# Cosine-attention block, then multi-head attention with a top-two expert layer

A Trainium2 kernel in raw Bass, and a series of changes to it. Each change is traced through the code, then its result is given.

`split_weights` cuts each fp32 weight that it is given into a high part and a remainder, `cosine_block` writes `x1_rows`, and `expert_block` applies sixteen-head attention and eight experts to it, batch by batch. In the attention, the sync queue loads each head's stacked bf16 parts into one of four slots of `q_stack` and `k_stack`; the tensor engine forms scores and the vector engine takes their maxima. The gpsimd engine splits each negated maximum into `neg_hi` and `neg_lo` and copies them into rows 96 and 97 of the head's slot, so that the transposed scores reach the scalar engine's `Exp` already shifted. The engines are ordered by semaphores: `Signal.at` gives a wait target of `b * per + more + n` plus a credit, which stands for uses before the first and has to be raised at the start. Two-deep buffers such as `f32`, `vh` and `neg_hi` are reused when the count for the use two steps earlier has arrived.

## The inputs

The reference program's inputs, by name, type and shape:

~~~text
L0_attn_x: float32 [4, 1024, 256]
L0_attn_Wq: float32 [256, 256]
L0_attn_bq: float32 [256]
L0_attn_Wk: float32 [256, 256]
L0_attn_bk: float32 [256]
L0_attn_Wv: float32 [256, 256]
L0_attn_bv: float32 [256]
L0_attn_W1: float32 [256, 256]
L0_attn_b1: float32 [256]
L0_attn_W2: float32 [1024, 256]
L0_attn_b2: float32 [1024]
L0_attn_W3: float32 [256, 1024]
L0_attn_b3: float32 [256]
L0_ffn_Wq: float32 [256, 256]
L0_ffn_Wk: float32 [256, 256]
L0_ffn_Wv: float32 [256, 256]
L0_ffn_Wo: float32 [256, 256]
L0_ffn_g1: float32 [256]
L0_ffn_b1: float32 [256]
L0_ffn_g2: float32 [256]
L0_ffn_b2: float32 [256]
L0_ffn_Wg: float32 [256, 8]
L0_ffn_W1: float32 [8, 256, 128]
L0_ffn_W2: float32 [8, 128, 256]
~~~

## The kernel

This version passes the check below. Parts that the changes do not touch are left out, as marked.

~~~python
from contextlib import ExitStack
import concourse.bass as bass
from concourse import mybir
ACT = mybir.ActivationFunctionType
ALU = mybir.AluOpType
AX = mybir.AxisListType
F32 = mybir.dt.float32
F32R = mybir.dt.float32r
BF16 = mybir.dt.bfloat16
U32 = mybir.dt.uint32
P = 128
B, S, D = 4, 1024, 256
HID = 1024
NH, DK = 16, 16
NE, EH = 8, 128
T = S // P
K = D // P
HALF = 512
C = S // HALF
TH = T // C
M2 = HID // P
LN_EPS = 1e-5
NORM_FLOOR = 1e-24
PARTS = 3
STACK = 6 * DK
SHIFT_ROWS = 2
HPI = 4
VW = 32
LAST_M = 9
class Signal:
    def __init__(self, ctx, nc, name, per, credit=0):
        self.sem, self.per, self.credit = nc.alloc_semaphore(name), per, credit
    def at(self, b, n, more=0):
        n += self.credit
        assert n > 0
        return b * self.per + more + n
def split_weights(nc, ident, mhalf, sources):
    with ExitStack() as ctx:
        stages = [ctx.enter_context(nc.sbuf_tensor(f"stage_{hi.name}", list(dram.shape), F32))
                  for dram, hi, lo in sources]
        loaded = [nc.alloc_semaphore(f"loaded_{hi.name}") for _, hi, _ in sources]
        hi_done = nc.alloc_semaphore(f"hi_done_from_{sources[0][1].name}")
        zeroed = nc.alloc_semaphore(f"ident_zeroed_{sources[0][1].name}")
        block = ctx.enter_context(nc.Block())
        @block.sync
        def _(sp):
            for (dram, hi, lo), stage, sem in zip(sources, stages, loaded):
                sp.dma_start(stage[:], dram).then_inc(sem, 16)
        @block.gpsimd
        def _(pool):
            if ident is not None:
                pool.memset(mhalf[:, :], -0.5)
                pool.memset(ident[:, :], 0.0).then_inc(zeroed, 1)
                pool.wait_ge(zeroed, 1)
                pool.affine_select(out=ident[:, :], in_=ident[:, :], compare_op=ALU.not_equal, fill=1.0,
                                   base=0, pattern=[[-1, P]], channel_multiplier=1)
        @block.scalar
        def _(act):
            for (dram, hi, lo), stage, sem in zip(sources, stages, loaded):
                act.wait_ge(sem, 16)
                act.activation(hi[:], stage[:], ACT.Copy).then_inc(hi_done, 1)
        @block.vector
        def _(dve):
            for n, ((dram, hi, lo), stage) in enumerate(zip(sources, stages)):
                dve.wait_ge(hi_done, n + 1)
                dve.tensor_tensor(lo[:], stage[:], hi[:].bitcast(F32), ALU.subtract)
class LayerNorm:
    def __init__(self, ctx, nc, name, mhalf):
        self.stats = ctx.enter_context(nc.sbuf_tensor(f"{name}_stats", [P, T, 6], F32))
        self.mean_var = ctx.enter_context(nc.sbuf_tensor(f"{name}_mean_var", [P, T, 2], F32))
        self.var_eps = ctx.enter_context(nc.sbuf_tensor(f"{name}_var_eps", [P, T], F32))
        self.rstd = ctx.enter_context(nc.sbuf_tensor(f"{name}_rstd", [P, T], F32))
        self.mhalf = mhalf
        self.stats_done = Signal(ctx, nc, f"{name}_stats_done", T)
        self.stats_seen = nc.alloc_semaphore(f"{name}_stats_seen")
        self.moments_done = Signal(ctx, nc, f"{name}_moments_done", T)
        self.eps_added = Signal(ctx, nc, f"{name}_eps_added", C)
        self.rstd_ready = Signal(ctx, nc, f"{name}_rstd_ready", C)
    def tile_stats(self, dve, b, t, src):
        dve.bn_stats(self.stats[:, t, :], src).then_inc(self.stats_done.sem, 1)
    def half_moments(self, dve, b, c):
        dve.wait_ge(self.stats_done.sem, self.stats_done.at(b, TH * c + TH))
        dve.sem_inc(self.stats_seen, 1)
        for t in range(TH * c, TH * c + TH):
            dve.bn_aggr(self.mean_var[:, t, :], self.stats[:, t, :]).then_inc(self.moments_done.sem, 1)
# ... lines 86 to 88 left out
    def half_rstd(self, pool, b, c):
        pool.wait_ge(self.eps_added.sem, self.eps_added.at(b, c + 1))
        half = slice(TH * c, TH * c + TH)
        pool.tensor_tensor(self.rstd[:, half], self.var_eps[:, half], self.mhalf[:, 0:TH],
                           ALU.pow).then_inc(self.rstd_ready.sem, 1)
    def wait_rstd(self, eng, b, c):
        eng.wait_ge(self.rstd_ready.sem, self.rstd_ready.at(b, c + 1))
# ... lines 96 to 102 left out
def cosine_block(nc, outer, ident, mhalf, x, x1, weights, b_qk, b_v, b_1, b_2, b_3):
    wqk, wv, w1, w2, w3 = weights
    with ExitStack() as ctx:
        def sb(name, shape, dt=F32):
            return ctx.enter_context(nc.sbuf_tensor(name, shape, dt))
        def signal(name, per, credit=0):
            return Signal(ctx, nc, name, per, credit)
        def pair(name, shape):
            return sb(f"{name}_hi", shape, F32R), sb(f"{name}_lo", shape, F32R)
# ... lines 112 to 135 left out
        banks = ctx.enter_context(nc.psum_tensor("banks", [P, 8, HALF], F32))
        X, Y = 0, 4
        ln_in = LayerNorm(ctx, nc, "ln_in", mhalf)
        ln_out = LayerNorm(ctx, nc, "ln_out", mhalf)
        consts = nc.alloc_semaphore("consts_loaded")
        ones_set = nc.alloc_semaphore("v_ones_set")
# ... lines 142 to 161 left out
        NF = 2 * (T + K + M2)
        tile_ready = signal("tile_ready", NF)
        f32_done = signal("f32_done", NF, NF)
        hi_done = signal("hi_done", NF)
        lo_done = signal("lo_done", NF, 2)
        o_ready = signal("o_ready", T)
# ... lines 168 to 176 left out
        CUT_P = [0, T]
# ... lines 178 to 187 left out
        x1b = x1.rearrange("b (t p) d -> b p t d", p=P)
        block = ctx.enter_context(nc.Block())
        @block.sync
        def _(sp):
            for dst, src in ((bqk_row[:, 0:D], b_qk[0]), (bqk_row[:, D:2 * D], b_qk[1]), (bv_row[:, 0, :], b_v),
                             (bv_row[:, 1, :], b_v), (b3_row[:, :], b_3)):
                sp.dma_start(dst, src.to_broadcast([P, D])).then_inc(consts, 16)
            sp.dma_start(b1_col[:, :], b_1).then_inc(consts, 16)
            sp.dma_start(b2_col[:, :], b_2).then_inc(consts, 16)
            def load_x(b):
                for c in range(C):
                    sp.dma_start(x_in[:, TH * c:TH * c + TH, :], xb[b, :, TH * c:TH * c + TH, :])\
                        .then_inc(x_loaded[c].sem, 16)
            def batch(b, last):
                if not last:
                    sp.wait_ge(x_normed.sem, x_normed.at(b, T))
                    load_x(b + 1)
                sp.wait_ge(qkT_ready.sem, qkT_ready.at(b, 4 * K))
                sp.dma_start(x_res, xb[b]).then_inc(xres_loaded.sem, 16)
                for c in range(C):
                    sp.wait_ge(x1_done.sem, x1_done.at(b, TH * c + TH))
                    sp.dma_start(x1b[b, :, TH * c:TH * c + TH, :], tok[:, TH * c:TH * c + TH, :])\
                        .then_inc(x1_stored[c].sem, 16)
            load_x(0)
            with sp.Fori(0, B - 1) as b:
                batch(b, False)
            batch(B - 1, True)
            for c in range(C):
                sp.wait_ge(x1_stored[c].sem, x1_stored[c].at(B - 1, 16))
        @block.gpsimd
        def _(pool):
            for part, value in zip(v, (1.0, 0.0)):
                pool.memset(part[:, :, D:D + 2].bitcast(F32), value).then_inc(ones_set, 1)
            def batch(b, last):
                for c in range(C):
                    pool.wait_ge(floored.sem, floored.at(b, c + 1))
                    half = slice(TH * c, TH * c + TH)
                    pool.tensor_tensor(rnorm[:, half, :], ssq_floor[:, half, :],
                                       mhalf[:, 0:2 * TH].rearrange("p (t u) -> p t u", u=2),
                                       ALU.pow).then_inc(rnorm_ready.sem, 1)
                if not last:
                    for c in range(C):
                        ln_in.half_rstd(pool, b + 1, c)
                for c in range(C):
                    ln_out.half_rstd(pool, b, c)
            for c in range(C):
                ln_in.half_rstd(pool, 0, c)
            with pool.Fori(0, B - 1) as b:
                batch(b, False)
            batch(B - 1, True)
        @block.scalar
        def _(act):
            for sig in (squared,):
                act.sem_inc(sig.sem, sig.credit)
            act.sem_inc(f32_done.sem, f32_done.credit)
            act.wait_ge(consts, 16 * 7)
            def cut_hi(b, n, hi):
                act.wait_ge(f32_done.sem, f32_done.at(b, n + 1))
                act.activation(hi, f32[:, n % 2, :], ACT.Copy).then_inc(hi_done.sem, 1)
            def make(b, n, func, **kw):
                act.wait_ge(tile_ready.sem, tile_ready.at(b, n + 1))
# ... lines 249 to 302 left out
        def _(dve):
            for sig in (lo_done, h3_biased):
                dve.sem_inc(sig.sem, sig.credit)
            for sig in x1_stored:
                dve.sem_inc(sig.sem, sig.credit)
            dve.wait_ge(consts, 16 * 7)
            def cut_lo(b, n, hi, lo):
                dve.wait_ge(hi_done.sem, hi_done.at(b, n + 1))
                dve.tensor_tensor(lo, f32[:, n % 2, :], hi.bitcast(F32), ALU.subtract).then_inc(lo_done.sem, 1)
            def attention_rows(b, c):
                for t in range(TH * c, TH * c + TH):
# ... lines 314 to 544 left out
def expert_block(nc, ident, mhalf, x1, out, weights, wg_in, cols):
    wqk, wv, wo, w1, w2 = weights
    with ExitStack() as ctx:
        def sb(name, shape, dt=F32):
            return ctx.enter_context(nc.sbuf_tensor(name, shape, dt))
        def signal(name, per, credit=0):
            return Signal(ctx, nc, name, per, credit)
        def pair(name, shape):
            return sb(f"{name}_hi", shape, F32R), sb(f"{name}_lo", shape, F32R)
# ... lines 554 to 562 left out
        parts = sb("parts", [P, 2, PARTS, HALF], BF16)
        q_stack = sb("q_stack", [P, HPI, S], BF16)
        k_stack = sb("k_stack", [P, HPI, S], BF16)
        probs = sb("probs", [P, 4 * 4, HALF])
# ... lines 567 to 574 left out
        neg = sb("neg", [T, 2, P])
        neg_hi = sb("neg_hi", [T, 2, P], BF16)
        neg_lo = sb("neg_lo", [T, 2, P], BF16)
        wg = sb("wg", [P, K, NE])
# ... lines 579 to 592 left out
        banks = ctx.enter_context(nc.psum_tensor("banks_b", [P, 8, HALF], F32))
        X, Y = 0, 4
        ST, PV = 4, 6
        q_dram = nc.dram_tensor("q_parts", [B, D, PARTS, S], BF16).ap()
        k_dram = nc.dram_tensor("k_parts", [B, D, PARTS, S], BF16).ap()
        o_dram = nc.dram_tensor("o_parts", [B, NH, P, HALF], F32).ap()
# ... lines 599 to 602 left out
        STEPS, STEP_GAP = 19, 6
        NST, NM, NMT = 2 * T, T + 1, NH * (T + 1)
        consts = nc.alloc_semaphore("b_consts_loaded")
        prepared = nc.alloc_semaphore("b_buffers_prepared")
        taken = {eng: nc.alloc_semaphore(f"wait_taken_{eng}") for eng in ("sp", "pool", "dve", "pe")}
# ... lines 608 to 611 left out
        f_done = signal("f_done", 2 * K)
        f_hi = signal("f_hi", 2 * K)
        f_lo = signal("f_lo", 2 * K, 2)
        NQ = 2 * K * C
        qk_ready = signal("b_qk_ready", NQ)
        part1_done = signal("part1_done", NQ)
        rest_done = signal("rest_done", NQ)
        part2_done = signal("part2_done", NQ)
        part3_done = signal("part3_done", NQ)
        parts_stored = [signal(f"parts_stored{n}", 16 * NQ // 2, 16) for n in range(2)]
        v_ready = signal("b_v_ready", T // 2)
        v_copied = signal("v_copied", T // 2)
        vh_ready = signal("vh_ready", NH)
        stack_loaded = [signal(f"stack_loaded{n}", 6 * 16 * NH // HPI) for n in range(HPI)]
        shift_loaded = [signal(f"shift_loaded{n}", 2 * 16 * NH // HPI, 32 * (n >= HPI - 2)) for n in range(HPI)]
        max_ready = signal("max_ready", NMT)
        max_read = signal("max_read", NMT, 2)
        neg_hi_done = signal("neg_hi_done", NH, 2)
        neg_lo_done = signal("neg_lo_done", NH, 2)
        st_ready = signal("st_ready", NH * NST)
        exp_done = signal("exp_done", NH * NST, 2)
        pv_done = signal("pv_done", 4 * NH, 8)
        o_copied = signal("o_copied", NH, 2)
        o_stored = [signal(f"o_stored{n}", 16 * NH // 2, 16) for n in range(2)]
        o_loaded = signal("o_loaded", C * 16 * 8)
        num_summed = signal("num_summed", C)
        den_summed = signal("den_summed", C)
        den_inverted = signal("b_den_inverted", C)
        o_divided = signal("o_divided", C)
# ... lines 641 to 660 left out
        up_hi = signal("up_hi", C * NE)
        up_lo = signal("up_lo", C * NE)
        down_ready = signal("down_ready", T)
        y_done = signal("y_done", T, T)
# ... lines 665 to 670 left out
        def m_index(q):
            return q if q < 2 else q + 1
        RING_0 = 2 * T + 1
        block = ctx.enter_context(nc.Block())
        @block.sync
        def _(sp):
            for n in cols:
                sp.dma_start(col[n][:, :], cols[n]).then_inc(consts, 16)
            sp.dma_start(wg[:, :, :], wg_in.rearrange("(k p) e -> p k e", p=P)).then_inc(consts, 16)
            def load_stack(b, slot, row):
                first = 0
                for part, many in ((0, 3), (1, 2), (2, 1)):
                    rows = slice(first, first + DK * many)
                    sp.dma_start(q_stack[rows, slot, :], q_dram[b, bass.ds(row, DK), part:part + 1, :]
                                 .rearrange("r p s -> p r s").to_broadcast([many, DK, S]))\
                        .then_inc(stack_loaded[slot].sem, 16)
                    sp.dma_start(k_stack[rows, slot, :], k_dram[b, bass.ds(row, DK), 0:many, :]
                                 .rearrange("r p s -> p r s")).then_inc(stack_loaded[slot].sem, 16)
                    first += DK * many
            def heads(b, i, last):
                for j in range(HPI):
                    if not last:
                        sp.wait_ge(st_ready.sem, st_ready.at(b, NST * (j + 1), i * HPI * NST))
                        sp.sem_inc(taken["sp"], 1)
                        load_stack(b, j, i * HPI * DK + (HPI + j) * DK)
                    sp.wait_ge(o_copied.sem, o_copied.at(b, j + 1, i * HPI))
                    sp.sem_inc(taken["sp"], 1)
                    sp.dma_start(o_dram[b, i * HPI + j], o_out[:, j % 2, :]).then_inc(o_stored[j % 2].sem, 16)
            with sp.Fori(0, B) as b:
# ... lines 700 to 703 left out
                for n in range(NQ):
# ... lines 705 to 708 left out
                    if n == 2 * C - 1:
                        for u in range(2):
                            sp.wait_ge(parts_stored[u].sem, parts_stored[u].at(b, 16 * (n + 1) // 2))
                        sp.sem_inc(taken["sp"], 1)
                        for slot in range(HPI):
                            load_stack(b, slot, slot * DK)
                for u in range(2):
                    sp.wait_ge(parts_stored[u].sem, parts_stored[u].at(b, 16 * NQ // 2))
                sp.sem_inc(taken["sp"], 1)
                with sp.Fori(0, NH // HPI - 1) as i:
                    heads(b, i, False)
                heads(b, NH // HPI - 1, True)
                for u in range(2):
                    sp.wait_ge(o_stored[u].sem, o_stored[u].at(b, 16 * NH // 2))
                sp.sem_inc(taken["sp"], 1)
                for c in range(C):
                    if c > 0:
                        sp.wait_ge(oT_lo.sem, oT_lo.at(b, c))
                    for odd in range(2):
                        row = VW * (2 * c + odd)
                        for k in range(K):
                            some = o_dram[b, NH // K * k:NH // K * (k + 1)]
                            sp.dma_start(o_in[:, odd, k, :], some[:, row:row + DK, :]).then_inc(o_loaded.sem, 16)
                            sp.dma_start(o_in[:, 2 + odd, k, :], some[:, row + DK:row + DK + 1, :]
                                         .to_broadcast([NH // K, DK, HALF])).then_inc(o_loaded.sem, 16)
                for c in range(C):
                    sp.wait_ge(cwT_copied.sem, cwT_copied.at(b, c + 1))
                    if c > 0:
                        sp.wait_ge(cw_spread.sem, cw_spread.at(b, c))
                    sp.dma_start(cw_row[0:1, :].rearrange("o (r p) -> o r p", p=P), cwT[:, c, :])\
                        .then_inc(cw_row_loaded.sem, 16)
                for c in range(C):
                    if c > 0:
                        sp.wait_ge(out_done.sem, out_done.at(b, TH * c))
                    sp.dma_start(x_res[:, :, :], x1b[b, :, TH * c:TH * c + TH, :]).then_inc(res_loaded.sem, 16)
                for c in range(C):
                    sp.wait_ge(out_done.sem, out_done.at(b, TH * c + TH))
                    sp.dma_start(outb[b, :, TH * c:TH * c + TH, :], xn[:, TH * c:TH * c + TH, :])\
                        .then_inc(out_stored[c].sem, 16)
            for c in range(C):
                sp.wait_ge(out_stored[c].sem, out_stored[c].at(B - 1, 16))
        @block.gpsimd
        def _(pool):
            for sig in (neg_hi_done, neg_lo_done):
                pool.sem_inc(sig.sem, sig.credit)
            pool.memset(q_stack[96:P, :, :], 0.0).then_inc(prepared, 1)
            pool.memset(k_stack[96:P, :, :], 1.0).then_inc(prepared, 1)
            pool.wait_ge(prepared, 2)
            pool.memset(vh[:, :, :, :], 0.0).then_inc(prepared, 1)
            pool.wait_ge(prepared, 3)
            pool.memset(vh[:, :, :, DK:DK + 1], 1.0).then_inc(prepared, 1)
            pool.iota(lane[:, :, :], [[0, TH], [1, NE]], base=0, channel_multiplier=0,
                      allow_small_or_imprecise_dtypes=True).then_inc(prepared, 1)
            pool.memset(neg_hi[:, :, :], 0.0).then_inc(prepared, 1)
            pool.wait_ge(prepared, 6)
            for slot in range(HPI - 2, HPI):
                for row in (STACK, STACK + 1):
                    pool.dma_start(q_stack[row:row + 1, slot, :].rearrange("o (t p) -> o t p", p=P),
                                   neg_hi[:, slot % 2, :]).then_inc(shift_loaded[slot].sem, 16)
            def negate_max(b, i, j, ring):
                slot = j % HPI
                pool.wait_ge(max_read.sem, max_read.at(b, ring, i * HPI * NM))
                before, turn = (slot + 2) % HPI, (j - 2) // HPI + 1
                pool.wait_ge(shift_loaded[before].sem, shift_loaded[before].at(b, 32 * turn, i * 32))
                pool.sem_inc(taken["pool"], 1)
                pool.tensor_copy(neg_hi[:, j % 2, :], neg[:, j % 2, :]).then_inc(neg_hi_done.sem, 1)
                pool.wait_ge(neg_hi_done.sem, neg_hi_done.at(b, j + 1, i * HPI))
                pool.tensor_tensor(neg_lo[:, j % 2, :], neg[:, j % 2, :], neg_hi[:, j % 2, :],
                                   ALU.subtract).then_inc(neg_lo_done.sem, 1)
                pool.wait_ge(neg_lo_done.sem, neg_lo_done.at(b, j + 1, i * HPI))
                pool.sem_inc(taken["pool"], 1)
                for row, src in ((STACK, neg_hi), (STACK + 1, neg_lo)):
                    pool.dma_start(q_stack[row:row + 1, slot, :].rearrange("o (t p) -> o t p", p=P),
                                   src[:, j % 2, :]).then_inc(shift_loaded[slot].sem, 16)
            def head_values(b, i, j):
                pool.wait_ge(pv_done.sem, pv_done.at(b, 4 * (j - 1), i * HPI * 4))
                pool.sem_inc(taken["pool"], 1)
                first = i * HPI * DK + j * DK
                pool.tensor_copy(vh[:, j % 2, :, 0:DK], v[:, :, bass.ds(first, DK)]).then_inc(vh_ready.sem, 1)
            def heads(b, i, last):
                for j in range(HPI):
                    if not (last and j == HPI - 1):
                        done = RING_0 + NM * j + (3 if not (last and j == HPI - 2) else 1)
                        negate_max(b, i, j + 1, done)
                        head_values(b, i, j + 1)
            with pool.Fori(0, B) as b:
                for c in range(C):
                    ln_z.half_rstd(pool, b, c)
                for c in range(C):
                    ln_a.half_rstd(pool, b, c)
                pool.wait_ge(v_copied.sem, v_copied.at(b, T // 2))
                head_values(b, 0, 0)
                negate_max(b, 0, 0, T + 1)
                with pool.Fori(0, NH // HPI - 1) as i:
                    heads(b, i, False)
                heads(b, NH // HPI - 1, True)
                for c in range(C):
                    ln_m.half_rstd(pool, b, c)
                for c in range(C):
                    pool.wait_ge(cw_row_loaded.sem, cw_row_loaded.at(b, 16 * (c + 1)))
                    if c > 0:
                        pool.wait_ge(up_done.sem, up_done.at(b, NE * c))
                    pool.sem_inc(taken["pool"], 1)
                    pool.partition_broadcast(cw_all, cw_row[0:1, :], channels=P).then_inc(cw_spread.sem, 1)
                for c in range(C):
                    ln_o.half_rstd(pool, b, c)
        @block.scalar
        def _(act):
            for sig in (exp_done, o_copied, *parts_stored, *o_stored):
                act.sem_inc(sig.sem, sig.credit)
            act.wait_ge(consts, 16 * (len(cols) + 1))
            def exponential(b, i, j, n):
                act.wait_ge(st_ready.sem, st_ready.at(b, NST * j + n + 1, i * HPI * NST))
                if n % 4 == 0:
                    act.wait_ge(pv_done.sem, pv_done.at(b, 4 * j + n // 4 - 3, i * HPI * 4))
                act.activation(probs[:, n, :], banks[:, ST + n % 2, :], ACT.Exp).then_inc(exp_done.sem, 1)
            def copy_o(b, i, j):
# ... lines 826 to 828 left out
            def heads(b, i, last):
                for j in range(HPI):
                    for n in range(NST):
                        exponential(b, i, j, n)
                        if n == 4 and j > 0:
                            copy_o(b, i, j - 1)
                copy_o(b, i, HPI - 1)
            with act.Fori(0, B) as b:
                for n in range(2 * K):
                    c, k = divmod(n, K)
                    act.wait_ge(xT_ready.sem, xT_ready.at(b, n + 1))
                    act.wait_ge(f_lo.sem, f_lo.at(b, n - 1))
                    act.activation(f32[:, n % 2, :], banks[:, X + n, :], ACT.Identity, bias=col["b1"][:, k:k + 1],
                                   scale=col["g1"][:, k:k + 1]).then_inc(f_done.sem, 1)
# ... lines 843 to 853 left out
                for n in range(T // 2):
                    act.wait_ge(v_ready.sem, v_ready.at(b, n + 1))
                    act.activation(v[:, 2 * n:2 * n + 2, :], banks[:, X + n, :].rearrange("p (u d) -> p u d", u=2),
                                   ACT.Copy).then_inc(v_copied.sem, 1)
                with act.Fori(0, NH // HPI - 1) as i:
                    heads(b, i, False)
                heads(b, NH // HPI - 1, True)
                for c in range(C):
                    act.wait_ge(o_divided.sem, o_divided.at(b, c + 1))
                    act.activation(oT[0][:, c, :, :], o_in[:, 1, :, :], ACT.Copy).then_inc(oT_hi.sem, 1)
                for c in range(C):
# ... lines 865 to 872 left out
                    if c > 0:
                        act.wait_ge(up_lo.sem, up_lo.at(b, NE * c))
                    act.activation(f32[0:NE, c, :], banks[0:NE, (X, Y)[c] + 2, :], ACT.Copy).then_inc(gT_copied.sem, 1)
                    act.wait_ge(choose.sem, choose.at(b, STEPS * c + STEP_GAP))
                    act.activation(gap_exp[:, TH * c:TH * c + TH], gap[:, TH * c:TH * c + TH], ACT.Exp)\
                        .then_inc(gap_exp_done.sem, 1)
                    for n in range(NE * c, NE * c + NE):
                        act.wait_ge(up_done.sem, up_done.at(b, n + 1))
                        act.activation(hidden[0][:, n % NE, :], f32[:, n % 2, :], ACT.Copy).then_inc(up_hi.sem, 1)
        @block.vector
        def _(dve):
            for sig in (f_lo, max_read, up_done, y_done):
                dve.sem_inc(sig.sem, sig.credit)
            dve.wait_ge(consts, 16 * (len(cols) + 1))
            dve.wait_ge(prepared, 6)
            def negated_maxima(b, i, head, done):
                step = done - 1
                dve.wait_ge(max_ready.sem, max_ready.at(b, done, i * HPI * NM))
                dve.wait_ge(neg_lo_done.sem, neg_lo_done.at(b, head - 1, i * HPI))
                dve.tensor_scalar(neg[:, head % 2, :], banks[0:T, 2 * (step % 2), 0:P], -1.0, None, ALU.mult)\
                    .then_inc(max_read.sem, 1)
            def tile_maximum(b, i, head, q, done):
                step = done - 1
                dve.wait_ge(max_ready.sem, max_ready.at(b, done, i * HPI * NM))
                dve.tensor_reduce(maxima[:, head % 2, q:q + 1], banks[:, 2 * (step % 2):2 * (step % 2) + 2, :],
                                  AX.XY, ALU.max).then_inc(max_read.sem, 1)
            def heads(b, i, last):
                for j in range(HPI):
                    base, more = RING_0 + NM * j, not (last and j >= HPI - 2)
                    for q in range(T):
                        if more:
                            tile_maximum(b, i, j + 2, q, base + m_index(q) + 1)
                        if q == 1 and not (last and j == HPI - 1):
                            negated_maxima(b, i, j + 1, base + (3 if more else 1))
# ... lines 907 to 933 left out
            def expert_input_lo(b, c):
                for k in range(K):
                    dve.wait_ge(xf_hi.sem, xf_hi.at(b, K * c + k + 1))
                    dve.tensor_tensor(xfT[1][:, k, :], xf32[:, k, :], xfT[0][:, k, :].bitcast(F32), ALU.subtract)\
                        .then_inc(xf_lo.sem, 1)
            def choose_experts(b, c):
                half, done = slice(TH * c, TH * c + TH), STEPS * c
                def after(step):
                    dve.wait_ge(choose.sem, choose.at(b, done + step))
                def step(instruction):
                    instruction.then_inc(choose.sem, 1)
                bank = banks[:, X + 3, 0:TH * NE].rearrange("p (t e) -> p t e", e=NE)
                dve.wait_ge(gate_ready.sem, gate_ready.at(b, c + 1))
                step(dve.tensor_copy(gate[:, half, :], bank))
                after(1)
                dve.sem_inc(taken["dve"], 1)
                for t in range(TH * c, TH * c + TH):
                    step(dve.max(top[:, t, :], gate[:, t, :]))
                after(5)
                step(dve.tensor_tensor(gap[:, half], top[:, half, 1], top[:, half, 0], ALU.subtract))
                for t in range(TH * c, TH * c + TH):
                    step(dve.max_index(top_at[:, t, :], top[:, t, :], gate[:, t, :]))
                after(10)
                step(dve.tensor_copy(top_lane[:, half, :], top_at[:, half, 0:2]))
                dve.wait_ge(gap_exp_done.sem, gap_exp_done.at(b, c + 1))
                step(dve.tensor_scalar(gap_sum[:, half], gap_exp[:, half], 1.0, None, ALU.add))
                after(12)
                step(dve.reciprocal(share[:, half, 0], gap_sum[:, half]))
                after(13)
                step(dve.tensor_tensor(share[:, half, 1], gap_exp[:, half], share[:, half, 0], ALU.mult))
# ... lines 964 to 972 left out
            def weights_out(b, c):
                dve.wait_ge(cwT_ready.sem, cwT_ready.at(b, c + 1))
                dve.tensor_copy(cwT[:, c, :], banks[0:TH * NE, X + 3, P:2 * P]).then_inc(cwT_copied.sem, 1)
            def expert_hidden(b, c):
                weights = cw_all.rearrange("p (t e s) -> p t e s", t=TH, e=NE)
                for n in range(NE * c, NE * c + NE):
                    e = n % NE
                    def lo(n):
                        dve.wait_ge(up_hi.sem, up_hi.at(b, n + 1))
                        dve.tensor_tensor(hidden[1][:, n % NE, :], f32[:, n % 2, :], hidden[0][:, n % NE, :]
                                          .bitcast(F32), ALU.subtract).then_inc(up_lo.sem, 1)
                    if e == 0:
                        dve.wait_ge(cw_spread.sem, cw_spread.at(b, c + 1))
                    dve.wait_ge(up_ready.sem, up_ready.at(b, n + 1))
                    if n >= 2:
                        dve.wait_ge(up_lo.sem, up_lo.at(b, n - 1))
                    dve.scalar_tensor_tensor(
                        out=f32[:, n % 2, :].rearrange("p (t s) -> p t s", t=TH),
                        in0=banks[:, X + n % 4, :].rearrange("p (t s) -> p t s", t=TH), scalar=0.0,
                        in1=weights[:, :, e, :], op0=ALU.max, op1=ALU.mult).then_inc(up_done.sem, 1)
                    if e > 0:
                        lo(n - 1)
                lo(NE * c + NE - 1)
            def block_rows(b, tiles):
                for t in tiles:
                    dve.wait_ge(down_ready.sem, down_ready.at(b, t + 1))
                    dve.tensor_tensor(xn[:, t, :], banks[:, Y + t % 4, 0:D], z[:, t, :], ALU.add)\
                        .then_inc(y_done.sem, 1)
                    dve.wait_ge(y_done.sem, y_done.at(b, t + 1))
                    ln_o.tile_stats(dve, b, t, xn[:, t, :])
            def block_output(b, c):
# ... lines 1004 to 1007 left out
                for t in range(TH * c, TH * c + TH):
                    dve.wait_ge(y_normed.sem, y_normed.at(b, t + 1))
                    dve.tensor_tensor(xn[:, t, :], xn[:, t, :], x_res[:, t % TH, :], ALU.add)\
                        .then_inc(out_done.sem, 1)
            for sig in out_stored:
                dve.sem_inc(sig.sem, sig.credit)
            with dve.Fori(0, B) as b:
                for c in range(C):
# ... lines 1016 to 1027 left out
                for c in range(C):
                    ln_a.wait_rstd(dve, b, c)
                    dve.wait_ge(out_stored[c].sem, out_stored[c].at(b, 0))
                    for t in range(TH * c, TH * c + TH):
                        ln_a.normalise(dve, t, xn[:, t, :], z[:, t, :]).then_inc(a_normed.sem, 1)
                for n in range(2 * K):
                    c, k = divmod(n, K)
                    half = slice(HALF * c, HALF * c + HALF)
                    dve.wait_ge(f_hi.sem, f_hi.at(b, n + 1))
                    dve.tensor_tensor(xT[1][:, k, half], f32[:, n % 2, :], xT[0][:, k, half].bitcast(F32),
                                      ALU.subtract).then_inc(f_lo.sem, 1)
                for n in range(NQ + 1):
                    if n < NQ:
                        scale = DK ** -0.5 if n // C % 2 == 0 else 1.0
                        if n < 2:
                            dve.wait_ge(f_lo.sem, f_lo.at(b, 2 * K))
                        dve.wait_ge(part1_done.sem, part1_done.at(b, n + 1))
                        dve.scalar_tensor_tensor(out=f32[:, n % 2, :], in0=banks[:, Y + n % 4, :], scalar=scale,
                                                 in1=parts[:, n % 2, 0, :], op0=ALU.mult, op1=ALU.subtract)\
                            .then_inc(rest_done.sem, 1)
                    if n > 0:
                        dve.wait_ge(part2_done.sem, part2_done.at(b, n))
                        dve.tensor_tensor(parts[:, (n - 1) % 2, 2, :], f32[:, (n - 1) % 2, :],
                                          parts[:, (n - 1) % 2, 1, :], ALU.subtract).then_inc(part3_done.sem, 1)
                for q in range(T):
                    tile_maximum(b, 0, 0, q, q + 1)
                negated_maxima(b, 0, 0, T + 1)
                for q in range(T):
                    tile_maximum(b, 0, 1, q, T + 1 + q + 1)
                with dve.Fori(0, NH // HPI - 1) as i:
                    heads(b, i, False)
                heads(b, NH // HPI - 1, True)
                attention_out(b, 0)
                attention_out(b, 1)
# ... lines 1062 to 1070 left out
                choose_experts(b, 1)
                block_rows(b, (0, 1))
                weights_out(b, 1)
                block_rows(b, (2, 3))
                ln_o.half_moments(dve, b, 0)
                expert_hidden(b, 1)
                block_output(b, 0)
                block_rows(b, range(TH, T))
                ln_o.half_moments(dve, b, 1)
                block_output(b, 1)
        @block.tensor
        def _(pe):
            for sig in (pv_done,):
                pe.sem_inc(sig.sem, sig.credit)
            pe.wait_ge(prepared, 6)
            def max_tile(b, i, head, q, done):
                slot, pair_of = head % HPI, (done - 1) % 2
                if q == 0:
                    pe.wait_ge(stack_loaded[slot].sem, stack_loaded[slot].at(b, 96 * (head // HPI + 1), i * 96))
                if done > 2:
                    pe.wait_ge(max_read.sem, max_read.at(b, done - 2, i * HPI * NM))
                for c in range(C):
                    mm = pe.matmul(banks[:, 2 * pair_of + c, :], q_stack[0:STACK, slot, P * q:P * q + P],
                                   k_stack[0:STACK, slot, HALF * c:HALF * c + HALF], start=True, stop=True)
                mm.then_inc(max_ready.sem, 1)
            def transpose_maxima(b, i, head, done, need):
                pe.wait_ge(max_read.sem, max_read.at(b, need, i * HPI * NM))
                pe.transpose(banks[0:T, 2 * ((done - 1) % 2), 0:P], maxima[:, head % 2, :], ident[:, :])\
                    .then_inc(max_ready.sem, 1)
            def transposed_scores(b, i, j, n):
                kt, c, slot = n // C, n % C, j
                if n == 0:
                    turn = 32 * (j // HPI + 1)
                    pe.wait_ge(shift_loaded[slot].sem, shift_loaded[slot].at(b, turn, i * 32))
                pe.wait_ge(exp_done.sem, exp_done.at(b, NST * j + n - 1, i * HPI * NST))
                rows = STACK + SHIFT_ROWS
                pe.matmul(banks[:, ST + n % 2, :], k_stack[0:rows, slot, P * kt:P * kt + P],
                          q_stack[0:rows, slot, HALF * c:HALF * c + HALF], start=True, stop=True)\
                    .then_inc(st_ready.sem, 1)
            def weigh_values(b, i, j, g):
# ... lines 1111 to 1114 left out
                for n in range(4 * g, 4 * g + 4):
                    kt, c = n // C, n % C
                    row = VW * (2 * c + kt % 2)
                    mm = pe.matmul(banks[row:row + VW, PV + j % 2, :], vh[:, j % 2, kt, :], probs[:, n, :],
                                   start=kt < 2, stop=kt >= T - 2)
                mm.then_inc(pv_done.sem, 1)
            def heads(b, i, last):
                for j in range(HPI):
                    base, more = RING_0 + NM * j, not (last and j >= HPI - 2)
                    for g in range(4):
                        tail = j == HPI - 1 and g == 3
                        transposed_scores(b, i, j, 4 * g)
                        if more:
                            max_tile(b, i, j + 2, 2 * g, base + m_index(2 * g) + 1)
                        transposed_scores(b, i, j, 4 * g + 1)
                        if g > 0:
                            weigh_values(b, i, j, g - 1)
                        elif j > 0:
                            weigh_values(b, i, j - 1, 3)
                        transposed_scores(b, i, j, 4 * g + 2)
                        if tail:
                            transposed_scores(b, i, j, 4 * g + 3)
                        if more:
                            max_tile(b, i, j + 2, 2 * g + 1, base + m_index(2 * g + 1) + 1)
                        if not tail:
                            transposed_scores(b, i, j, 4 * g + 3)
                        if g == 0 and not (last and j == HPI - 1):
                            transpose_maxima(b, i, j + 1, base + (3 if more else 1), base + (1 if more else 0))
                weigh_values(b, i, HPI - 1, 3)
# ... lines 1144 to 1166 left out
            def gate_rows(b, c):
                pe.wait_ge(gT_copied.sem, gT_copied.at(b, c + 1))
                if c > 0:
                    pe.wait_ge(up_done.sem, up_done.at(b, NE * c))
                pe.sem_inc(taken["pe"], 1)
                for q in range(TH):
                    mm = pe.transpose(banks[:, X + 3, NE * q:NE * q + NE], f32[0:NE, c, P * q:P * q + P],
# ... lines 1174 to 1194 left out
            def experts_down(b, c, tiles):
                for t in tiles:
# ... lines 1197 to 1202 left out
                    for e in range(NE):
                        if q == 0:
                            pe.wait_ge(up_lo.sem, up_lo.at(b, NE * c + e + 1))
                        mm = three_products(pe, banks[:, Y + q, 0:D], [h[:, e, P * q:P * q + P] for h in hidden],
                                            [w[:, e, :] for w in w2], e == 0, e == NE - 1)
                    mm.then_inc(down_ready.sem, 1)
            with pe.Fori(0, B) as b:
# ... lines 1210 to 1218 left out
                for n in range(NQ):
# ... lines 1220 to 1222 left out
                    if n < C:
                        pe.wait_ge(f_lo.sem, f_lo.at(b, K * (n + 1)))
                    if n >= 4:
                        pe.wait_ge(rest_done.sem, rest_done.at(b, n - 3))
# ... lines 1227 to 1244 left out
                for q in range(T):
                    max_tile(b, 0, 1, q, T + 1 + q + 1)
                with pe.Fori(0, NH // HPI - 1) as i:
                    heads(b, i, False)
                heads(b, NH // HPI - 1, True)
                pe.wait_ge(max_read.sem, max_read.at(b, NMT))
                pe.wait_ge(exp_done.sem, exp_done.at(b, NH * NST))
                pe.wait_ge(o_copied.sem, o_copied.at(b, NH))
                project_attention(b, 0)
                project_attention(b, 1)
# ... lines 1255 to 1265 left out
def build(nc, a, out):
    x = a["x"]
    x1 = nc.dram_tensor("x1_rows", [B, S, D], F32).ap()
    with ExitStack() as ctx:
        ident = ctx.enter_context(nc.sbuf_tensor("ident", [P, P], F32))
        mhalf = ctx.enter_context(nc.sbuf_tensor("minus_half", [P, 2 * T], F32))
        def rows(w):
            return w.rearrange("(k p) n -> p k n", p=P)
        def pair(inner, name, shape):
            return tuple(inner.enter_context(nc.sbuf_tensor(f"{name}_{part}", shape, F32R)) for part in ("hi", "lo"))
# ... lines 1276 to 1301 left out
def kernel(**inputs):
# ... lines 1303 to 1306 left out
    aps = {n: nc.dram_tensor(f"in_{n}", v.shape, F32, kind="ExternalInput").ap() for n, v in arrays.items()}
    out = nc.dram_tensor("out", [B, S, D], F32, kind="ExternalOutput").ap()
# ... lines 1309 to 1312 left out
~~~

## The check

Each version is built for the chip and then run in the instruction-level simulator with its race detector on. The run must end, and the outputs must be finite and agree with the reference within bounds. A version can fail by a data race (a PSUM bank conflict among them), a semaphore race, a deadlock, NaN or inf, wrong values, a read of memory that it has not written, or a refusal by the build. The simulator fills memory that was never written with NaN and refuses most reads of bytes that still belong to an earlier tile.

## Change 1, to the kernel above

~~~diff
--- before.py
+++ after.py
@@ -32,7 +32,7 @@
         self.sem, self.per, self.credit = nc.alloc_semaphore(name), per, credit
     def at(self, b, n, more=0):
         n += self.credit
-        assert n > 0
+        assert n >= 0
         return b * self.per + more + n
 def split_weights(nc, ident, mhalf, sources):
     with ExitStack() as ctx:
@@ -623,7 +623,7 @@
         v_copied = signal("v_copied", T // 2)
         vh_ready = signal("vh_ready", NH)
         stack_loaded = [signal(f"stack_loaded{n}", 6 * 16 * NH // HPI) for n in range(HPI)]
-        shift_loaded = [signal(f"shift_loaded{n}", 2 * 16 * NH // HPI, 32 * (n >= HPI - 2)) for n in range(HPI)]
+        shift_loaded = [signal(f"shift_loaded{n}", 2 * 16 * NH // HPI) for n in range(HPI)]
         max_ready = signal("max_ready", NMT)
         max_read = signal("max_read", NMT, 2)
         neg_hi_done = signal("neg_hi_done", NH, 2)
@@ -720,7 +720,6 @@
                 heads(b, NH // HPI - 1, True)
                 for u in range(2):
                     sp.wait_ge(o_stored[u].sem, o_stored[u].at(b, 16 * NH // 2))
-                sp.sem_inc(taken["sp"], 1)
                 for c in range(C):
                     if c > 0:
                         sp.wait_ge(oT_lo.sem, oT_lo.at(b, c))
~~~

The change drops the 32 credit from the last two `shift_loaded` signals while keeping the preparatory copies that raise them, lets `at` return zero, and removes one `sem_inc` on `taken["sp"]`. Two things are to be checked: whether each `shift_loaded` wait in `transposed_scores` implies that head's shift rows are in `q_stack`, and whether the `o_in` loads start only after the `o_stored` waits.

`transposed_scores` awaits `shift_loaded[slot].at(b, turn, i * 32)` with `turn` 32. On slots 0 and 1 that is the head's own two copies of 16. On slots 2 and 3 the preparatory loop adds 2 x 16 = 32 as well, so without the credit head 2's target of 32 is met before its own rows are copied: the count is one turn short.

On the sync queue both `o_stored` waits, at 16 + 128(b + 1), stand ahead of the `o_in` loads on the queue that issues them. The removed line raised `taken["sp"]` alone, so this place holds.

An earlier break lies in `negate_max(b, 0, 0, T + 1)`. There `before` is 2 and `turn` is (0 - 2) // 4 + 1 = 0, so in batch 0 the target is 0 and the wait passes at once. Slot 2's preparatory copies read `neg_hi[:, 0, :]`; head 0's `tensor_copy` writes the same half. The other waits ahead of it, such as `prepared`, `v_copied` and `max_read`, count other events. Head 0 comes before head 2, so this unordered write over a running read is met first.

Verdict: it fails with a data race.

Result: the version failed with a data race.

~~~text
RaceCondition: Single-core race (core 0)
WRITE(neg_hi) without proper synchronization with prior op READ(neg_hi) that updates shift_loaded2 to 32, but this WRITE only waited on shift_loaded2 >= 0. The prior op is SDMA packets on SWDGE queue 0 (qPoolDynamic) engines 0,1,2,3,4,5,6,7 (#1 on engine 0).
Prior Instruction I-3067 :  PL DMACopy out=[dt.bfloat16@q_stack_set+399360:[[4096, 1], [128, 8], [1, 128]]] in=[dt.bfloat16@neg_hi_set:[[256, 8], [1, 1], [1, 128]]] queue=qPoolDynamic mode=Copy oob_is_err=True cce_op=AluOpType.bypass single_packet=False ant_dge_precooked=False  update:S[shift_loaded2]+=16
Current Instruction I-3110 :  PL TensorCopy out=[dt.bfloat16@neg_hi_set:[[256, 8], [1, 128]]] in=[dt.float32@neg_set:[[256, 8], [1, 128]]]  update:S[neg_hi_done]++1
~~~

## Change 2, to the kernel above

~~~diff
--- before.py
+++ after.py
@@ -623,7 +623,7 @@
         v_copied = signal("v_copied", T // 2)
         vh_ready = signal("vh_ready", NH)
         stack_loaded = [signal(f"stack_loaded{n}", 6 * 16 * NH // HPI) for n in range(HPI)]
-        shift_loaded = [signal(f"shift_loaded{n}", 2 * 16 * NH // HPI, 32 * (n >= HPI - 2)) for n in range(HPI)]
+        shift_loaded = [signal(f"shift_loaded{n}", 2 * 16 * NH // HPI, 32) for n in range(HPI)]
         max_ready = signal("max_ready", NMT)
         max_read = signal("max_read", NMT, 2)
         neg_hi_done = signal("neg_hi_done", NH, 2)
@@ -720,7 +720,6 @@
                 heads(b, NH // HPI - 1, True)
                 for u in range(2):
                     sp.wait_ge(o_stored[u].sem, o_stored[u].at(b, 16 * NH // 2))
-                sp.sem_inc(taken["sp"], 1)
                 for c in range(C):
                     if c > 0:
                         sp.wait_ge(oT_lo.sem, oT_lo.at(b, c))
@@ -749,7 +748,7 @@
                 sp.wait_ge(out_stored[c].sem, out_stored[c].at(B - 1, 16))
         @block.gpsimd
         def _(pool):
-            for sig in (neg_hi_done, neg_lo_done):
+            for sig in (neg_hi_done, neg_lo_done, *shift_loaded):
                 pool.sem_inc(sig.sem, sig.credit)
             pool.memset(q_stack[96:P, :, :], 0.0).then_inc(prepared, 1)
             pool.memset(k_stack[96:P, :, :], 1.0).then_inc(prepared, 1)
@@ -759,12 +758,7 @@
             pool.memset(vh[:, :, :, DK:DK + 1], 1.0).then_inc(prepared, 1)
             pool.iota(lane[:, :, :], [[0, TH], [1, NE]], base=0, channel_multiplier=0,
                       allow_small_or_imprecise_dtypes=True).then_inc(prepared, 1)
-            pool.memset(neg_hi[:, :, :], 0.0).then_inc(prepared, 1)
-            pool.wait_ge(prepared, 6)
-            for slot in range(HPI - 2, HPI):
-                for row in (STACK, STACK + 1):
-                    pool.dma_start(q_stack[row:row + 1, slot, :].rearrange("o (t p) -> o t p", p=P),
-                                   neg_hi[:, slot % 2, :]).then_inc(shift_loaded[slot].sem, 16)
+            pool.wait_ge(prepared, 5)
             def negate_max(b, i, j, ring):
                 slot = j % HPI
                 pool.wait_ge(max_read.sem, max_read.at(b, ring, i * HPI * NM))
@@ -884,7 +878,7 @@
             for sig in (f_lo, max_read, up_done, y_done):
                 dve.sem_inc(sig.sem, sig.credit)
             dve.wait_ge(consts, 16 * (len(cols) + 1))
-            dve.wait_ge(prepared, 6)
+            dve.wait_ge(prepared, 5)
             def negated_maxima(b, i, head, done):
                 step = done - 1
                 dve.wait_ge(max_ready.sem, max_ready.at(b, done, i * HPI * NM))
@@ -984,8 +978,6 @@
                     if e == 0:
                         dve.wait_ge(cw_spread.sem, cw_spread.at(b, c + 1))
                     dve.wait_ge(up_ready.sem, up_ready.at(b, n + 1))
-                    if n >= 2:
-                        dve.wait_ge(up_lo.sem, up_lo.at(b, n - 1))
                     dve.scalar_tensor_tensor(
                         out=f32[:, n % 2, :].rearrange("p (t s) -> p t s", t=TH),
                         in0=banks[:, X + n % 4, :].rearrange("p (t s) -> p t s", t=TH), scalar=0.0,
@@ -1039,8 +1031,6 @@
                 for n in range(NQ + 1):
                     if n < NQ:
                         scale = DK ** -0.5 if n // C % 2 == 0 else 1.0
-                        if n < 2:
-                            dve.wait_ge(f_lo.sem, f_lo.at(b, 2 * K))
                         dve.wait_ge(part1_done.sem, part1_done.at(b, n + 1))
                         dve.scalar_tensor_tensor(out=f32[:, n % 2, :], in0=banks[:, Y + n % 4, :], scalar=scale,
                                                  in1=parts[:, n % 2, 0, :], op0=ALU.mult, op1=ALU.subtract)\
@@ -1082,7 +1072,7 @@
         def _(pe):
             for sig in (pv_done,):
                 pe.sem_inc(sig.sem, sig.credit)
-            pe.wait_ge(prepared, 6)
+            pe.wait_ge(prepared, 5)
             def max_tile(b, i, head, q, done):
                 slot, pair_of = head % HPI, (done - 1) % 2
                 if q == 0:
~~~

The change replaces the preparatory shift copies by a `sem_inc` of 32 on every `shift_loaded` semaphore, lowers the `prepared` waits to 5, and drops two vector-engine waits and one `sem_inc`. Two things are to be checked: whether each `scalar_tensor_tensor` overwrites an `f32` slot only after the slot's earlier readers, and whether every `shift_loaded` wait matches the copies it stands for.

With K = 2, the subtracts of steps 2 and 3 are the last to read `f32[:, 0, :]` and `f32[:, 1, :]` before the query and key loop. That loop's `scalar_tensor_tensor` for n = 0 then writes slot 0 behind `part1_done` alone. The scalar engine's last printed wait on `f_lo`, `f_lo.at(b, n - 1)` at n = 3, and the tensor engine's `f_lo.at(b, K * (n + 1))` at n = 0 each cover two subtracts, steps 0 and 1. Step 2's read is therefore not known to be complete when slot 0 is overwritten. The Trainium skill's "VectorE: DVE Perf Modes" draws an op's last input as taken before the next issues, but adds that a next op that is not held starts earlier; either way the check asks for a wait, and none is left.

`expert_hidden` has the same gap between `lo(n - 2)` and the write of n, but it runs later in the batch.

All four `shift_loaded` semaphores are raised by 32, and `at` adds 32. Head 0's target on slot 2 is 32, with no earlier copy reading `neg_hi`; `transposed_scores` awaits 64 on slot 0, credit plus two copies. These counts match, and the first race remains.

Verdict: it fails with a data race.

Result: the version failed with a data race.

~~~text
RaceCondition: Single-core race (core 0)
WRITE(f32_b) without proper synchronization with prior op READ(f32_b) which is DVE instruction #713, but this WRITE is only synchronized with DVE instructions through #712.
Prior Instruction I-4379 : DVE TensorTensor wait:S[f_hi]>=R[DVE_tmp_4376] out=[dt.float32r@cut_lo_set+512:[[4096, 128], [1, 512]]] in=[dt.float32@f32_b_set:[[1024, 128], [1, 512]], dt.float32@cut_hi_set+512:[[4096, 128], [1, 512]]] op=AluOpType.subtract  update:S[f_lo]++1
[cut]
~~~

## Change 3, to the kernel above

~~~diff
--- before.py
+++ after.py
@@ -32,7 +32,7 @@
         self.sem, self.per, self.credit = nc.alloc_semaphore(name), per, credit
     def at(self, b, n, more=0):
         n += self.credit
-        assert n > 0
+        assert n >= 0
         return b * self.per + more + n
 def split_weights(nc, ident, mhalf, sources):
     with ExitStack() as ctx:
@@ -623,7 +623,7 @@
         v_copied = signal("v_copied", T // 2)
         vh_ready = signal("vh_ready", NH)
         stack_loaded = [signal(f"stack_loaded{n}", 6 * 16 * NH // HPI) for n in range(HPI)]
-        shift_loaded = [signal(f"shift_loaded{n}", 2 * 16 * NH // HPI, 32 * (n >= HPI - 2)) for n in range(HPI)]
+        shift_loaded = [signal(f"shift_loaded{n}", 2 * 16 * NH // HPI) for n in range(HPI)]
         max_ready = signal("max_ready", NMT)
         max_read = signal("max_read", NMT, 2)
         neg_hi_done = signal("neg_hi_done", NH, 2)
@@ -720,7 +720,6 @@
                 heads(b, NH // HPI - 1, True)
                 for u in range(2):
                     sp.wait_ge(o_stored[u].sem, o_stored[u].at(b, 16 * NH // 2))
-                sp.sem_inc(taken["sp"], 1)
                 for c in range(C):
                     if c > 0:
                         sp.wait_ge(oT_lo.sem, oT_lo.at(b, c))
@@ -759,12 +758,7 @@
             pool.memset(vh[:, :, :, DK:DK + 1], 1.0).then_inc(prepared, 1)
             pool.iota(lane[:, :, :], [[0, TH], [1, NE]], base=0, channel_multiplier=0,
                       allow_small_or_imprecise_dtypes=True).then_inc(prepared, 1)
-            pool.memset(neg_hi[:, :, :], 0.0).then_inc(prepared, 1)
-            pool.wait_ge(prepared, 6)
-            for slot in range(HPI - 2, HPI):
-                for row in (STACK, STACK + 1):
-                    pool.dma_start(q_stack[row:row + 1, slot, :].rearrange("o (t p) -> o t p", p=P),
-                                   neg_hi[:, slot % 2, :]).then_inc(shift_loaded[slot].sem, 16)
+            pool.wait_ge(prepared, 5)
             def negate_max(b, i, j, ring):
                 slot = j % HPI
                 pool.wait_ge(max_read.sem, max_read.at(b, ring, i * HPI * NM))
@@ -884,7 +878,7 @@
             for sig in (f_lo, max_read, up_done, y_done):
                 dve.sem_inc(sig.sem, sig.credit)
             dve.wait_ge(consts, 16 * (len(cols) + 1))
-            dve.wait_ge(prepared, 6)
+            dve.wait_ge(prepared, 5)
             def negated_maxima(b, i, head, done):
                 step = done - 1
                 dve.wait_ge(max_ready.sem, max_ready.at(b, done, i * HPI * NM))
@@ -1082,7 +1076,7 @@
         def _(pe):
             for sig in (pv_done,):
                 pe.sem_inc(sig.sem, sig.credit)
-            pe.wait_ge(prepared, 6)
+            pe.wait_ge(prepared, 5)
             def max_tile(b, i, head, q, done):
                 slot, pair_of = head % HPI, (done - 1) % 2
                 if q == 0:
~~~

The change removes the `neg_hi` memset, the preparatory shift copies and their `shift_loaded` credit, lowers the `prepared` waits to 5, lets `at` return zero, and drops one `sem_inc`. Two things are to be checked: whether `negate_max` may run its first two heads with `shift_loaded` targets that need no copy, and whether five `prepared` increments cover all that the vector and tensor engines use.

Head j's `tensor_copy` writes `neg_hi[:, j % 2, :]`, last read by head j - 2's copies into slot (j + 2) % 4, which add 2 x 16. For heads 0 and 1 `turn` is 0, so the target on slots 2 and 3 is 128 * b. In batch 0 that is 0, and with the preparatory copies gone there is no earlier reader. In batch 1 it is 128: four turns of 32, through heads 14 and 15. From head 2 on, `32 * turn` plus `i * 32` counts the copies through head j - 2. `transposed_scores` awaits 32 on its slot in the first trip, which that head's own two copies supply.

The gpsimd block raises `prepared` once each for `q_stack`, `k_stack`, `vh`, the ones column of `vh` and `lane`. Five increments exist, so a count of 5 means that all five writes are complete. `neg_hi` needs no initial value: its copies to `q_stack` follow the `tensor_copy` and the `neg_hi_done` wait.

The dropped `sem_inc` stood behind the `o_stored` waits, which still precede the `o_in` loads on the issuing queue.

Verdict: it passes the check.

Result: the version passed the check.

## Change 4, on top of change 3

~~~diff
--- before.py
+++ after.py
@@ -623,7 +623,7 @@
         v_copied = signal("v_copied", T // 2)
         vh_ready = signal("vh_ready", NH)
         stack_loaded = [signal(f"stack_loaded{n}", 6 * 16 * NH // HPI) for n in range(HPI)]
-        shift_loaded = [signal(f"shift_loaded{n}", 2 * 16 * NH // HPI) for n in range(HPI)]
+        shift_loaded = [signal(f"shift_loaded{n}", 2 * 16 * NH // HPI, 32) for n in range(HPI)]
         max_ready = signal("max_ready", NMT)
         max_read = signal("max_read", NMT, 2)
         neg_hi_done = signal("neg_hi_done", NH, 2)
~~~

The change gives all four `shift_loaded` signals a credit of 32, which `at` adds to every wait target. Two things are to be checked: whether each `shift_loaded` semaphore is raised by 32 beyond the copies of `negate_max` before its first wait, and whether `negate_max` and `transposed_scores` can reach their targets for every head.

The gpsimd block opens with `for sig in (neg_hi_done, neg_lo_done):`, which raises two other signals. Each `shift_loaded` semaphore starts at 0 and is raised by the two copies in `negate_max`, 16 each: head 0 feeds slot 0, head 1 slot 1, head 2 slot 2, head 3 slot 3. The credit of 32 has no increment behind it.

`negate_max(b, 0, 0, T + 1)` computes `before` 2 and `turn` 0, so it awaits 0 + 32 on `shift_loaded[2]`, which is 0. The first increments there are head 2's copies, later on the same gpsimd queue, so that queue waits for itself.

The tensor engine stands in `transposed_scores(b, 0, 0, 0)`, awaiting 32 + 32 = 64 on `shift_loaded[0]`; head 0's copies sit behind the stuck wait and would bring only 32. Its `max_tile` for head 2 comes after, so `max_ready` rests at `RING_0` = 17 while the vector engine wants 18. The scalar engine awaits the first `st_ready` and the sync queue the sixteenth. Nothing can move.

Verdict: it deadlocks.

Result: the version deadlocked.

~~~text
DeadlockException: Deadlock detected!
simulate(): machine quiescent with 6 timeline(s) still parked — deadlock:
  Core 0: PL waits for an instruction of its own.
  The program has branches, so an instruction said to be still to come may never run.
  Core 0: PL is stuck at I-3106 (EventSemaphore, just before kernel.py:768): shift_loaded2 (Sem157) is 0 and must be >= 32. PL I-3182 (DMACopy, kernel.py:775) would add 16, but comes 29 instructions after this wait, on the same engine; 3 more instructions would add to it.
  Core 0: DVE is stuck at I-4503 (TensorReduce, kernel.py:891): max_ready (Sem159) is 17 and must be >= 18. PE I-5294 (Matmult, kernel.py:1087) adds 1 on each pass of its loop, and PE is stuck in that loop at I-7026; 71 more instructions would add to it.
[cut]
~~~

## Change 5, on top of change 3

~~~diff
--- before.py
+++ after.py
@@ -878,7 +878,7 @@
             for sig in (f_lo, max_read, up_done, y_done):
                 dve.sem_inc(sig.sem, sig.credit)
             dve.wait_ge(consts, 16 * (len(cols) + 1))
-            dve.wait_ge(prepared, 5)
+            dve.wait_ge(prepared, 6)
             def negated_maxima(b, i, head, done):
                 step = done - 1
                 dve.wait_ge(max_ready.sem, max_ready.at(b, done, i * HPI * NM))
~~~

The change raises the vector engine's opening wait on `prepared` from 5 to 6 and leaves the other engines' waits at 5. Two things are to be checked: whether the instructions in the `gpsimd` block raise `prepared` to the count that the vector engine awaits, and whether the waits in `negate_max` and `max_tile` can be met given when the vector engine starts.

In the version it starts from, the gpsimd block raises `prepared` for the memsets of `q_stack` and `k_stack`, for the two memsets of `vh` and for the `iota` into `lane`. That is five increments, each made once, ahead of the batch loop. The gpsimd and tensor engines await 5 and go on. The vector engine awaits 6, so with the semaphore resting at 5 its wait stands for good, ahead of `with dve.Fori(0, B) as b:`.

Before that wait the vector engine has raised its credits, so `max_read` is 2 and `f_lo` is 2. `max_tile` with `done` 3 awaits `max_read` at 1 + 2 = 3, and `negate_max` for head 0 awaits `T + 1` + 2 = 11; both are raised by `tile_maximum` and `negated_maxima`, which lie behind the vector engine's wait. Sooner still, the tensor engine at n = 0 awaits `f_lo` at 2 + 2 = 4, which needs two subtracts of the vector engine.

The tensor and gpsimd engines wait on the vector engine, and it waits on a sixth increment that has no source. The kernel cannot end.

Verdict: it deadlocks.

Result: the version deadlocked.

~~~text
DeadlockException: Deadlock detected!
simulate(): machine quiescent with 22 timeline(s) still parked — deadlock:
  The program has branches, so an instruction said to be still to come may never run.
  Core 0: DVE is stuck at I-4243 (EventSemaphore): b_buffers_prepared (Sem128) is 5 and must be >= 6. Everything found on this core that adds to it has run; P
~~~

## Change 6, on top of change 3

~~~diff
--- before.py
+++ after.py
@@ -32,7 +32,7 @@
         self.sem, self.per, self.credit = nc.alloc_semaphore(name), per, credit
     def at(self, b, n, more=0):
         n += self.credit
-        assert n >= 0
+        assert n > 0
         return b * self.per + more + n
 def split_weights(nc, ident, mhalf, sources):
     with ExitStack() as ctx:
@@ -623,7 +623,7 @@
         v_copied = signal("v_copied", T // 2)
         vh_ready = signal("vh_ready", NH)
         stack_loaded = [signal(f"stack_loaded{n}", 6 * 16 * NH // HPI) for n in range(HPI)]
-        shift_loaded = [signal(f"shift_loaded{n}", 2 * 16 * NH // HPI) for n in range(HPI)]
+        shift_loaded = [signal(f"shift_loaded{n}", 2 * 16 * NH // HPI, 32 * (n >= HPI - 2)) for n in range(HPI)]
         max_ready = signal("max_ready", NMT)
         max_read = signal("max_read", NMT, 2)
         neg_hi_done = signal("neg_hi_done", NH, 2)
@@ -720,6 +720,7 @@
                 heads(b, NH // HPI - 1, True)
                 for u in range(2):
                     sp.wait_ge(o_stored[u].sem, o_stored[u].at(b, 16 * NH // 2))
+                sp.sem_inc(taken["sp"], 1)
                 for c in range(C):
                     if c > 0:
                         sp.wait_ge(oT_lo.sem, oT_lo.at(b, c))
~~~

The change restores the strict assertion in `at`, the 32 credit on the last two `shift_loaded` signals, and the `sem_inc` on `taken["sp"]` after the `o_stored` waits. Two things are to be checked: whether every `at` call yields a positive count before the batch offset, and whether `shift_loaded[2]` and `shift_loaded[3]` receive the 32 that their credit adds to each wait.

In `negate_max`, slots 0 and 1 are awaited by heads 2 and 3, with `turn` 1 and n = 32. Slots 2 and 3 are awaited by heads 0 and 1 with `turn` 0, and the credit makes n = 32. `transposed_scores` asks for 32 or, with credit, 64. These counts are positive, so `assert n > 0` lets them through.

In the version it starts from, the gpsimd block goes from the `iota` and `pool.wait_ge(prepared, 5)` to the heads, and its `sem_inc` loop names `neg_hi_done` and `neg_lo_done`. `shift_loaded[2]` starts at 0 and is first raised by head 2's two copies. Head 0's `negate_max` awaits 32 on it, ahead of head 2 on the same queue, so the gpsimd engine waits for itself.

The tensor engine awaits 32 on `shift_loaded[0]` for head 0, whose copies lie behind that wait. Its next `max_tile` follows, so the vector engine lacks `max_ready` 18; the scalar engine lacks the first `st_ready`, and the sync queue the sixteenth. The circle is closed.

Verdict: it deadlocks.

Result: the version deadlocked.

~~~text
DeadlockException: Deadlock detected!
simulate(): machine quiescent with 6 timeline(s) still parked — deadlock:
  Core 0: PL waits for an instruction of its own.
  The program has branches, so an instruction said to be still to come may never run.
  Core 0: PL is stuck at I-3107 (EventSemaphore, just before kernel.py:769): shift_loaded2 (Sem157) is 0 and must be >= 32. PL I-3181 (DMACopy, kernel.py:776) would add 16, but comes 28 instructions after this wait, on the same engine; 3 more instructions would add to it.
  Core 0: DVE is stuck at I-4502 (TensorReduce, kernel.py:892): max_ready (Sem159) is 17 and must be >= 18. PE I-5293 (Matmult, kernel.py:1088) adds 1 on each pass of its loop, and PE is stuck in that loop at I-7029; 71 more instructions would add to it.
[cut]
~~~

## Change 7, to the kernel above

~~~diff
--- before.py
+++ after.py
@@ -808,7 +808,6 @@
                     pool.wait_ge(cw_row_loaded.sem, cw_row_loaded.at(b, 16 * (c + 1)))
                     if c > 0:
                         pool.wait_ge(up_done.sem, up_done.at(b, NE * c))
-                    pool.sem_inc(taken["pool"], 1)
                     pool.partition_broadcast(cw_all, cw_row[0:1, :], channels=P).then_inc(cw_spread.sem, 1)
                 for c in range(C):
                     ln_o.half_rstd(pool, b, c)
@@ -884,7 +883,7 @@
             for sig in (f_lo, max_read, up_done, y_done):
                 dve.sem_inc(sig.sem, sig.credit)
             dve.wait_ge(consts, 16 * (len(cols) + 1))
-            dve.wait_ge(prepared, 6)
+            dve.wait_ge(prepared, 5)
             def negated_maxima(b, i, head, done):
                 step = done - 1
                 dve.wait_ge(max_ready.sem, max_ready.at(b, done, i * HPI * NM))
~~~

The change removes the `taken["pool"]` increment before `partition_broadcast` and lowers the vector engine's wait on `prepared` from 6 to 5. Two things are to be checked: whether `partition_broadcast` reads `cw_row` and writes `cw_all` only after its `cw_row_loaded` and `up_done` waits, and whether a `prepared` count of 5 implies that every prepared buffer the vector engine uses is written.

The sync queue loads `cw_row` and adds 16 per c; the gpsimd queue awaits 16 * (c + 1) ahead of `partition_broadcast`. For c = 1 the load itself awaits `cw_spread.at(b, 1)`, the first broadcast's end, and the gpsimd queue awaits eight further `up_done`, one for each `scalar_tensor_tensor` that reads `cw_all`. These waits stand on the queue that issues the broadcast. The removed line raised `taken["pool"]` and ordered neither buffer.

`prepared` is raised by `q_stack` and `k_stack` (awaited at 2), `vh` (awaited at 3), then the ones column, `lane` and `neg_hi`. The Trainium skill's "GPSIMD Engine Reference" says that a core starts an instruction when it has finished its share of the one before, and that an instruction completes when all eight cores are done. The fifth increment therefore stands for the first five writes, `lane` included. The sixth is `neg_hi`, which the gpsimd queue's own copies read behind `pool.wait_ge(prepared, 6)`; the vector engine's part of the maximum is `neg`. Lowering its wait to 5 loses no buffer it uses.

Verdict: it passes the check.

Result: the version passed the check.

## Change 8, on top of change 7

~~~diff
--- before.py
+++ after.py
@@ -32,7 +32,7 @@
         self.sem, self.per, self.credit = nc.alloc_semaphore(name), per, credit
     def at(self, b, n, more=0):
         n += self.credit
-        assert n > 0
+        assert n >= 0
         return b * self.per + more + n
 def split_weights(nc, ident, mhalf, sources):
     with ExitStack() as ctx:
@@ -623,7 +623,7 @@
         v_copied = signal("v_copied", T // 2)
         vh_ready = signal("vh_ready", NH)
         stack_loaded = [signal(f"stack_loaded{n}", 6 * 16 * NH // HPI) for n in range(HPI)]
-        shift_loaded = [signal(f"shift_loaded{n}", 2 * 16 * NH // HPI, 32 * (n >= HPI - 2)) for n in range(HPI)]
+        shift_loaded = [signal(f"shift_loaded{n}", 2 * 16 * NH // HPI) for n in range(HPI)]
         max_ready = signal("max_ready", NMT)
         max_read = signal("max_read", NMT, 2)
         neg_hi_done = signal("neg_hi_done", NH, 2)
@@ -808,6 +808,7 @@
                     pool.wait_ge(cw_row_loaded.sem, cw_row_loaded.at(b, 16 * (c + 1)))
                     if c > 0:
                         pool.wait_ge(up_done.sem, up_done.at(b, NE * c))
+                    pool.sem_inc(taken["pool"], 1)
                     pool.partition_broadcast(cw_all, cw_row[0:1, :], channels=P).then_inc(cw_spread.sem, 1)
                 for c in range(C):
                     ln_o.half_rstd(pool, b, c)
@@ -1081,7 +1082,7 @@
         def _(pe):
             for sig in (pv_done,):
                 pe.sem_inc(sig.sem, sig.credit)
-            pe.wait_ge(prepared, 6)
+            pe.wait_ge(prepared, 5)
             def max_tile(b, i, head, q, done):
                 slot, pair_of = head % HPI, (done - 1) % 2
                 if q == 0:
~~~

The change lets `at` return zero, removes the credit from the last two `shift_loaded` signals, restores the `taken["pool"]` increment before `partition_broadcast`, and lowers the tensor engine's `prepared` wait to 5. Two things are to be checked: whether five `prepared` increments cover what the tensor engine reads, and whether the `shift_loaded` waits in `transposed_scores` and `negate_max` each count the copies they need.

`max_tile` reads rows 0 to 95, `q_stack[0:STACK, ...]`, which arrive through `stack_loaded`. The prepared rows and `vh` are first read in `heads`, from `transposed_scores(b, 0, 0, 0)` on, which awaits 32 on `shift_loaded[0]`. Slot 0 is raised by head 0's copies, issued after `pool.wait_ge(prepared, 6)`, so all six writes are complete by then. Five is enough for the tensor engine's opening wait.

The preparatory loop issues two copies each for slots 2 and 3, reading `neg_hi[:, slot % 2, :]` and adding 32. `negate_max` for head 0 has `before` 2 and `turn` (0 - 2) // 4 + 1 = 0; without the credit its target in batch 0 is 0. The wait passes while slot 2's copies may still be reading `neg_hi[:, 0, :]`, and the `tensor_copy` of head 0 writes that half. The read and the write are unordered.

`transposed_scores` for head 2 is short as well: its target of 32 on slot 2 is met by the preparatory copies. Head 0's write comes earlier, so the race on `neg_hi` is met first.

Verdict: it fails with a data race.

Result: the version failed with a data race.

~~~text
RaceCondition: Single-core race (core 0)
WRITE(neg_hi) without proper synchronization with prior op READ(neg_hi) that updates shift_loaded2 to 32, but this WRITE only waited on shift_loaded2 >= 0. The prior op is SDMA packets on SWDGE queue 0 (qPoolDynamic) engines 0,1,2,3,4,5,6,7 (#1 on engine 0).
Prior Instruction I-3068 :  PL DMACopy out=[dt.bfloat16@q_stack_set+399360:[[4096, 1], [128, 8], [1, 128]]] in=[dt.bfloat16@neg_hi_set:[[256, 8], [1, 1], [1, 128]]] queue=qPoolDynamic mode=Copy oob_is_err=True cce_op=AluOpType.bypass single_packet=False ant_dge_precooked=False  update:S[shift_loaded2]+=16
Current Instruction I-3111 :  PL TensorCopy out=[dt.bfloat16@neg_hi_set:[[256, 8], [1, 128]]] in=[dt.float32@neg_set:[[256, 8], [1, 128]]]  update:S[neg_hi_done]++1
~~~

## Change 9, on top of change 7

~~~diff
--- before.py
+++ after.py
@@ -32,7 +32,7 @@
         self.sem, self.per, self.credit = nc.alloc_semaphore(name), per, credit
     def at(self, b, n, more=0):
         n += self.credit
-        assert n > 0
+        assert n >= 0
         return b * self.per + more + n
 def split_weights(nc, ident, mhalf, sources):
     with ExitStack() as ctx:
@@ -808,6 +808,7 @@
                     pool.wait_ge(cw_row_loaded.sem, cw_row_loaded.at(b, 16 * (c + 1)))
                     if c > 0:
                         pool.wait_ge(up_done.sem, up_done.at(b, NE * c))
+                    pool.sem_inc(taken["pool"], 1)
                     pool.partition_broadcast(cw_all, cw_row[0:1, :], channels=P).then_inc(cw_spread.sem, 1)
                 for c in range(C):
                     ln_o.half_rstd(pool, b, c)
@@ -1081,7 +1082,7 @@
         def _(pe):
             for sig in (pv_done,):
                 pe.sem_inc(sig.sem, sig.credit)
-            pe.wait_ge(prepared, 6)
+            pe.wait_ge(prepared, 5)
             def max_tile(b, i, head, q, done):
                 slot, pair_of = head % HPI, (done - 1) % 2
                 if q == 0:
~~~

The change lets `at` return zero, restores the `taken["pool"]` increment before `partition_broadcast`, and lowers the tensor engine's wait on `prepared` from 6 to 5. Two things are to be checked: whether a `prepared` count of 5 covers the memsets of `q_stack`, `k_stack` and `vh`, and whether `transposed_scores` reads the shift rows only after both the preparatory and the per-head copies due by then.

The gpsimd queue awaits `prepared` at 2 before the first `vh` memset and at 3 before the ones column, so `q_stack`, `k_stack` and the zeros of `vh` are written before increments four to six can come. The tensor engine's first read of the prepared rows is `transposed_scores(b, 0, 0, 0)`, since `max_tile` stops at row `STACK` = 96, and `weigh_values` comes later still. That first read awaits 32 on `shift_loaded[0]`, fed by head 0's copies, which are issued behind `pool.wait_ge(prepared, 6)`. The ones column is complete too.

Slots 2 and 3 receive 32 from the preparatory copies, and their credit adds 32 to each target. Head 0's `negate_max` awaits 32 on slot 2, so those copies have finished with `neg_hi[:, 0, :]` before it is rewritten. `transposed_scores` for head 2 awaits 64: 32 preparatory plus head 2's two copies of 16. Slots 0 and 1 have neither.

`assert n >= 0` alters no target, and the restored `sem_inc` stands behind the two waits that already order `partition_broadcast`.

Verdict: it passes the check.

Result: the version passed the check.
